# A change to a kernel

A Trainium2 kernel in raw Bass. Each change is traced through the code before it is run; then its result is given, and at the end why.

## The inputs

From the reference program:

~~~python
kernel_name = 'mk_xattn_ffn_d4_seqx_r4_22c72f'
~~~

The reference program's inputs, by name, type and shape:

~~~text
x: float32 [8, 256, 256]
ctx_768: float32 [8, 256, 192]
mask_BxS2_bf1: bool [8, 256]
L0_xattn_Wq: float32 [256, 256]
L0_xattn_Wk: float32 [192, 256]
L0_xattn_Wv: float32 [192, 256]
L0_xattn_Wo: float32 [256, 256]
L0_ffn_Wr: float32 [256, 8]
L0_ffn_W1: float32 [8, 256, 1024]
L0_ffn_W2: float32 [8, 1024, 256]
L1_xattn_Wv: float32 [128, 256]
L1_xattn_bv: float32 [128]
L1_xattn_Wt: float32 [128, 192]
L1_xattn_bt: float32 [128]
L1_ffn_wqkv: float32 [2, 256, 1536]
L1_ffn_q_scale: float32 [2, 64]
L1_ffn_k_scale: float32 [2, 64]
L1_ffn_wo: float32 [2, 512, 256]
L1_ffn_ln_g: float32 [2, 256]
L1_ffn_ln_b: float32 [2, 256]
L1_ffn_w1: float32 [2, 256, 1364]
L1_ffn_b1: float32 [2, 1364]
L1_ffn_w2: float32 [2, 682, 256]
L1_ffn_b2: float32 [2, 256]
L2_xattn_Wq: float32 [256, 256]
L2_xattn_bq: float32 [256]
L2_xattn_Wk: float32 [192, 256]
L2_xattn_bk: float32 [256]
L2_xattn_Wv: float32 [192, 256]
L2_xattn_bv: float32 [256]
L2_xattn_Wo: float32 [256, 256]
L2_xattn_bo: float32 [256]
L2_xattn_scale: float32 [1]
L2_ffn_Wg: float32 [256, 8]
L2_ffn_W1: float32 [8, 256, 1024]
L2_ffn_b1: float32 [8, 1024]
L2_ffn_W2: float32 [8, 1024, 256]
L2_ffn_b2: float32 [8, 256]
L2_ffn_Ws1: float32 [256, 1024]
L2_ffn_bs1: float32 [1024]
L2_ffn_Ws2: float32 [1024, 256]
L2_ffn_bs2: float32 [256]
L3_xattn_Wq: float32 [256, 256]
L3_xattn_Wk: float32 [192, 256]
L3_xattn_Wv: float32 [192, 256]
L3_xattn_Wo: float32 [256, 256]
L3_xattn_bo: float32 [256]
L3_ffn_router_weight: float32 [16, 256]
L3_ffn_router_bias: float32 [16]
L3_ffn_w_gate: float32 [16, 128, 256]
L3_ffn_w_up: float32 [16, 128, 256]
L3_ffn_w_down: float32 [16, 256, 128]
~~~

## The kernel

This version passes the check below. Parts that the changes do not touch are left out, as marked.

~~~python
from contextlib import ExitStack
import numpy as np
import concourse.bass as bass
from concourse import mybir
F32 = mybir.dt.float32
BF16 = mybir.dt.bfloat16
F32R = mybir.dt.float32r
U8, U32, I32 = mybir.dt.uint8, mybir.dt.uint32, mybir.dt.int32
ALU = mybir.AluOpType
ACT = mybir.ActivationFunctionType
AX_X = mybir.AxisListType.X
ds = bass.ds
P = 128
B, S, D = 8, 256, 256
T = B * S
NT = T // P
KD = D // P
DC = 192
KC = [P, DC - P]
GROUP = 512
NG = T // GROUP
TPG = GROUP // P
EPS = 1e-5
HUGE = 1e30
HEADS, HD, SLOT = 16, 16, 32
# ... lines 26 to 28 left out
SLOT_ROWS = -(-(2 * T // P + E - 1) // 8) * 8 * P
E3, I3, NGRP3, TOPG3, TOPK3, SCALED3 = 16, 128, 4, 2, 4, 2.5
HSIM = 128
DEPTH, LH, LD, WIN = 2, 8, 64, 128
INNER = LH * LD
HID = int(D * 4 * 2 / 3)
HC_FF = -(-HID // P)
HPAD = HC_FF * P
# ... lines 37 to 51 left out
        self.sem, self.base = sem, base
    def __call__(self, n):
        return self.sem, self.base + n
    def spent(self, n):
        self.base += n
class Steps:
    def __init__(self, count, i=0, per=0):
        self.count, self.at, self.n = count, i * per, 0
    def mark(self, ins):
        self.n += 1
        return ins.then_inc(self.count.sem, 1)
    def settle(self, eng):
        eng.wait_ge(*self.count(self.at + self.n))
    def link(self, eng, ins):
        self.mark(ins)
        self.settle(eng)
class Core:
    def __init__(self, nc, ctx, dram):
        self.nc, self.ctx, self.dram, self.counts, self.tensors = nc, ctx, dram, {}, 0
        for names, base in ((SIGNALS, START), (DMA_SIGNALS, 0)):
            for name in names:
                self.counts[name] = Signal(ctx.enter_context(nc.semaphore(name)), base)
        self.x = self.sb("x_res", [P, NT, D])
        self.xT = self.sb("xn_T", [P, KD, T])
        self.xn = self.sb("xn_tok", [P, NT, D])
        self.ctxT = self.sb("ctx_T", [P, 2, T])
        self.eye = self.sb("eye", [P, 3 * P])
        self.ident = self.eye[:, P:2 * P]
        self.stats = self.sb("x_stats", [P, NT, 2, 3])
        self.ones = self.sb("ones", [P, P])
        self.half = self.sb("pow_half", [P, 2, P])
        self.zero = self.sb("zero", [P, 1, D])
        self.ps = ctx.enter_context(nc.psum_tensor("ps", [P, 8, 512], F32))
    def sb(self, name, shape, dt=F32, ctx=None):
        self.tensors += 1
# ... lines 87 to 92 stand in the diff
        def raise_signals(eng, quarter):
            for name in SIGNALS[quarter::4]:
# ... lines 95 to 97 left out
        def _(dve):
            raise_signals(dve, 0)
        @block.tensor
        def _(pe):
            raise_signals(pe, 1)
        @block.scalar
        def _(act):
            raise_signals(act, 2)
        @block.gpsimd
        def _(pool):
            raise_signals(pool, 3)
            nc.gpsimd.memset(c.ones[:], 1.0).then_inc(set_up.sem, 1)
            nc.gpsimd.memset(c.half[:, 0], 0.5).then_inc(set_up.sem, 1)
            nc.gpsimd.memset(c.half[:, 1], -0.5).then_inc(set_up.sem, 1)
            nc.gpsimd.memset(c.zero[:], 0.0).then_inc(set_up.sem, 1)
            pool.sem_inc(set_up.sem, START)
            pool.wait_ge(*set_up(4))
# ... lines 115 to 119 left out
        def _(sp):
            sp.dma_start(c.dram["out"], c.x[:]).then_inc(stored.sem, 16)
            sp.wait_ge(*stored(16))
    stored.spent(16)
NORM_GROUPS = ((0, 4), (4, NT))
def tile_stats(c, t):
    tile = c.x[:, t] if isinstance(t, int) else c.x[:, ds(t, 1)].squeeze(1)
    stats = c.stats[:, t] if isinstance(t, int) else c.stats[:, ds(t, 1)].squeeze(1)
    return c.nc.vector.bn_stats(stats.rearrange("p a b -> p (a b)"), tile)
# ... lines 129 to 135 left out
        diff, scaled, both, square = self.diff[at], self.scaled[at], self.sum[at], self.square[at]
# ... lines 137 to 142 left out
def norm_phase(c, transposed=True, fetch=None):
    nc, ctx = c.nc, ExitStack()
    stepped, variance, powered = c.sig("dve_step"), c.sig("variance"), c.sig("powered")
    normed, turned, put = c.sig("normed"), c.sig("turned"), c.sig("xT_put")
    RING = 4
    count = [0]
    with ctx:
        def sb(name, shape):
            return c.sb("ln_" + name, shape, ctx=ctx)
        rstd, var = sb("rstd", [P, NT]), sb("var", [P, NT])
        moments = Moments(c, sb, [P, NT])
        block = ctx.enter_context(nc.Block(no_gpsimd_drain=True))
        @block.vector
        def _(dve):
            step = Steps(stepped)
            for lo, hi in NORM_GROUPS:
                st, at = c.stats[:, lo:hi], (slice(None), slice(lo, hi))
# ... lines 160 to 170 left out
        def _(pool):
            for n, (lo, hi) in enumerate(NORM_GROUPS):
                pool.wait_ge(*variance(n + 1))
                nc.gpsimd.tensor_tensor(rstd[:, lo:hi], var[:, lo:hi], c.half[:, 1, lo:hi], ALU.pow
                                        ).then_inc(powered.sem, 1)
            pool.wait_ge(*powered(len(NORM_GROUPS)))
        if fetch:
            @block.sync
            def _(sp):
                fetch(sp)
# ... lines 181 to 186 stand in the diff
                    pe.wait_ge(*normed(t + 1))
                    for k in range(KD):
# ... lines 189 to 194 stand in the diff
                    act.wait_ge(*turned(t + 1))
                    nc.scalar.copy(c.xT[:, :, t * P:(t + 1) * P],
                                   c.ps[:, t % RING, 0:D].rearrange("p (k t) -> p k t", k=KD)).then_inc(put.sem, 1)
    stepped.spent(count[0])
    for sgn, n in ((variance, len(NORM_GROUPS)), (powered, len(NORM_GROUPS)), (normed, NT)):
        sgn.spent(n)
# ... lines 201 to 203 left out
def shifted_norm_phase(c, z, zstats, w_in, affine, fetch):
    nc, ctx = c.nc, ExitStack()
# ... lines 206 to 209 left out
    normed, turned, put = c.sig("normed"), c.sig("turned"), c.sig("xT_put")
    RING, H = 4, D // 2
    S_BANK, R_BANK, F_BANK = 5, 6, 5
    count = [0]
    with ctx:
        def sb(name, shape):
            return c.sb("sn_" + name, shape, ctx=ctx)
        half, var = sb("half", [P, 2, NT, 2]), sb("var", [P, NT])
# ... lines 218 to 220 left out
        block = ctx.enter_context(nc.Block(no_gpsimd_drain=True))
        @block.vector
        def _(dve):
# ... lines 224 to 230 left out
            at = (slice(None), slice(None))
# ... lines 232 to 251 left out
        def _(pool):
            for n, (lo, hi) in enumerate(NORM_GROUPS):
                pool.wait_ge(*variance(n + 1))
                nc.gpsimd.tensor_tensor(mr[:, 1, lo:hi], var[:, lo:hi], c.half[:, 1, lo:hi], ALU.pow
                                        ).then_inc(powered.sem, 1)
            pool.wait_ge(*powered(len(NORM_GROUPS)))
        @block.sync
        def _(sp):
            fetch(sp)
        @block.tensor
# ... lines 262 to 267 stand in the diff
            nc.tensor.matmul(to, down, by_pair[:, :, :, :, 1], start=True, stop=False)
# ... lines 269 to 274 stand in the diff
                pe.wait_ge(*powered(n + 1))
                nc.tensor.matmul(out[:, :, lo:hi], raise_, rows[:, :, lo:hi], start=True, stop=False)
                nc.tensor.matmul(out[:, :, lo:hi, 0], wrap_up, rows[0:32, :, lo:hi, 1], start=False, stop=True
                                 ).then_inc(raised.sem, 1)
            for t in range(NT):
                if t >= RING:
                    pe.wait_ge(*put(t - RING + 1))
                pe.wait_ge(*normed(t + 1))
                for k in range(KD):
# ... lines 284 to 289 stand in the diff
        @block.scalar
        def _(act):
            act.wait_ge(*w_in(16))
            def put_half(dst, src, k):
                return nc.scalar.activation(dst, src, ACT.Identity, scale=affine[:, 0, k:k + 1], bias=affine[:, 1, k:k + 1])
            for t in range(NT):
# ... lines 296 to 298 left out
                put_half(c.xT[:, 1, t * P + 1:t * P + 1 + n], c.ps[:, t % RING, P:P + n], 1).then_inc(put.sem, 1)
# ... lines 300 to 302 left out
    for sgn, n in ((halves, 1), (shifted, 1), (variance, len(NORM_GROUPS)), (powered, len(NORM_GROUPS)),
                   (raised, len(NORM_GROUPS)), (raised_put, len(NORM_GROUPS)), (normed, NT), (turned, NT), (put, NT),
                   (first_set, 1), (first_made, 1)):
        sgn.spent(n)
def xattn_phase(c, tag, masked=False, scale=0.25, biased=False, scale_in=False):
    nc, ctx, dram = c.nc, ExitStack(), c.dram
# ... lines 309 to 312 left out
    (loaded, mstep, k_proj, k_put, k_rest, q_proj, q_put, q_rest, stepped, variance, powered, normed, turned, x_put, v_proj, v_put, scored, max_put, max_turned, topped, scored_T, exped, weighed, o_put, o_turned, inverted, o_normed, on_turned, on_put, y_done, y_added, bias_added) = (
        c.sig(n) for n in names)
# ... lines 315 to 319 left out
    PAIRS, HALF, CH, HPCH, SLOTS = HEADS // 2, HEADS // 2, 4, 4, 8
# ... lines 321 to 324 left out
    count = [0]
    ROWS_M = 3 * HD + masked
    MAX_AT = ROWS_M
    ROWS_S = ROWS_M + 1
    K_LOADS = 6 + 2 * masked
    with ctx:
        def sb(name, shape, dt=F32):
            return c.sb("xa_" + name, shape, dt, ctx)
# ... lines 333 to 356 left out
        block = ctx.enter_context(nc.Block(no_gpsimd_drain=True))
        S_BANK, M_BANK, O_BANK, Y_BANK, W_BANK = 0, 3, 5, 6, 7
# ... lines 359 to 394 left out
                sp.dma_start(c.ctxT[:, :, lo:hi], dram["ctxT"][:, :, lo:hi]).then_inc(ctx_in[0].sem, 16)
                lo, hi = GROUPS[0]
                sp.dma_start(c.x[:, lo:hi], dram["x"][:, lo:hi]).then_inc(x_in[0].sem, 16)
                sp.dma_start(c.eye[:], dram["ident"]).then_inc(ident_in.sem, 16)
# ... lines 399 to 450 left out
                sp.dma_start(c.ctxT[:, :, lo:hi], dram["ctxT"][:, :, lo:hi]).then_inc(ctx_in[1].sem, 16)
# ... lines 452 to 471 left out
        def _(pe):
# ... lines 473 to 553 left out
            def weigh(b, ch):
                pe.wait_ge(*exped(HEADS * b + HPCH * (ch + 1)))
                pe.wait_ge(*o_put(CH * b + ch))
                if ch == 0:
                    pe.wait_ge(*v_put(b + 1))
# ... lines 559 to 575 left out
            def turn_back(b):
                pe.wait_ge(*o_normed(2 * b + 2))
                pe.wait_ge(*topped(min(2 * b + 5, 2 * B)))
                for k in range(KD):
                    for qt in range(2):
                        ins = nc.tensor.transpose(c.ps[:, Y_BANK, k * S + qt * P:k * S + (qt + 1) * P],
                                                  on[:, qt, k * P:(k + 1) * P], c.ident[:])
                ins.then_inc(on_turned.sem, 1)
            def output(b):
                pe.wait_ge(*on_put(b + 1))
                for qt in range(2):
                    for k in range(KD):
# ... lines 588 to 603 stand in the diff
                if k == 2:
                    pe.wait_ge(*loaded(16 * n_loads))
                    project_values(0)
                elif k == 4:
                    turn_maxima(0, 0)
                elif k == 5:
# ... lines 610 to 615 stand in the diff
                    if k == 0:
                        turn_maxima(b, 1)
# ... lines 618 to 651 left out
        def _(act):
            bank = c.ps[:, W_BANK].rearrange("p (c t) -> p c t", c=KD)
# ... lines 654 to 891 left out
    for sgn in (variance, powered):
# ... lines 893 to 900 left out
        for sgn in (mask_in, ident_in, *ctx_in, *x_in):
# ... lines 902 to 904 left out
    for sgn in (k_sent, q_sent):
# ... lines 906 to 912 left out
    for sgn, n in ((k_proj, 1), (k_put, 1), (k_rest, 1), (q_proj, 1), (q_put, 1), (q_rest, 1),
                   (normed, 1), (turned, 1), (x_put, 1), (v_proj, 1), (v_put, 1), (scored, HEADS),
                   (max_put, HEADS), (max_turned, 2), (topped, 2), (scored_T, HEADS), (exped, HEADS), (weighed, CH),
                   (o_put, CH), (o_turned, 2), (inverted, 2), (o_normed, 2), (on_turned, 1), (on_put, 1), (y_done, 1),
                   (y_added, 1)):
# ... lines 918 to 937 left out
        ins = nc.tensor.transpose(c.ps[:, lg_bank, t * n:(t + 1) * n], lgT[0:n, t * P:(t + 1) * P],
                                  c.ident[0:n, 0:n])
    ins.then_inc(made.sem, 1)
def softmax_router(c, tag, top, weights, slots, rows_back, firsts, passed=None, shared=None):
    nc, ctx = c.nc, ExitStack()
    loaded, made, copied, step_s = c.sig("weights_in"), c.sig("logits"), c.sig("logitsT_put"), c.sig("dve_step")
    shifted, exped, chosen, counted = c.sig("shifted"), c.sig("exped"), c.sig("chosen"), c.sig("counted")
    with ctx:
        def sb(name, shape):
            return c.sb("ro_" + name, shape, F32, ctx)
# ... lines 948 to 952 left out
        before, run = sb("before", [P, 2, NT, E]), sb("run", [P, NT, E])
# ... lines 954 to 956 left out
        count = [0]
        def fetch(sp):
            sp.dma_start(wr[:], c.dram[tag + "wr"]).then_inc(loaded.sem, 16)
            sp.dma_start(upto[:], c.dram["upto"]).then_inc(loaded.sem, 16)
            sp.dma_start(own_row[:], c.dram["own_row"]).then_inc(loaded.sem, 16)
            for dst, name in ((tri, "tri8"), (edges, "tile_edges")):
                sp.dma_start(dst[:], c.dram[name].partition_broadcast(P)).then_inc(loaded.sem, 16)
            if shared:
                shared.fetch(sp)
        norm_phase(c, fetch=fetch)
        block = ctx.enter_context(nc.Block(no_gpsimd_drain=True))
# ... lines 968 to 981 left out
        def _(act):
            for g in range(NG):
                act.wait_ge(*made(g + 1))
                nc.scalar.copy(lgT[0:E, g * GROUP:(g + 1) * GROUP], c.ps[0:E, g % 2, :]).then_inc(copied.sem, 1)
            act.wait_ge(*shifted(1))
            nc.scalar.activation(pr[:].rearrange("p t e -> p (t e)"), v[:].rearrange("p t e -> p (t e)"),
                                 ACT.Exp).then_inc(exped.sem, 1)
            if shared:
                shared.activate(act, 0)
# ... lines 991 to 1066 left out
    for sgn in (shifted, exped, chosen, counted):
# ... lines 1068 to 1070 left out
def dispatch_phase(c, tag, top, slots, passed, xgT, load, shared=None):
    nc, ctx = c.nc, ExitStack()
    PART = 4
# ... lines 1074 to 1076 left out
    turned, put, passing = c.sig("turned"), c.sig("xT_put"), c.sig("dve_step")
    with ctx:
        xg = c.sb("di_rows", [P, 2, PART, D], ctx=ctx)
        block = ctx.enter_context(nc.Block(no_gpsimd_drain=True))
        @block.gpsimd
        def _(pool):
            pool.wait_ge(*zeroed(16 * B))
            for t in range(NT):
                for n in range(top):
                    nc.gpsimd.indirect_dma_start(c.dram["rows_in"], bass.IndirectOffsetOnAxis(slots[:, n, t:t + 1], 0),
                                                 c.xn[:, t], None).then_inc(sent.sem, 16)
            pool.wait_ge(*sent(16 * top * NT))
# ... lines 1089 to 1118 left out
        def _(act):
            if shared:
                with act.Fori(1, NG) as g:
                    shared.activate(act, g)
            with act.Fori(0, parts // 2) as i:
                for s in range(2):
                    act.wait_ge(*turned(2 * i + s + 1))
                    nc.scalar.copy(xgT[:, ds((2 * i + s) * PART, PART)].rearrange("p a k t -> p (a k t)"),
                                   c.ps[:, 6 * s:6 * s + 2].rearrange("p b n -> p (b n)")).then_inc(put.sem, 1)
        @block.vector
        def _(dve):
            if shared:
                with dve.Fori(1, NG) as g:
                    shared.add(dve, g)
            else:
                with dve.Fori(0, NT) as t:
                    xt = c.x[:, ds(t, 1)].squeeze(1)
                    nc.vector.scalar_tensor_tensor(xt, c.xn[:, ds(t, 1)].squeeze(1), passed[:, ds(t, 1)], xt, ALU.mult,
                                                   ALU.add).then_inc(passing.sem, 1)
# ... lines 1138 to 1154 left out
    def fetch(self, sp):
        for dst, name in ((self.w1, "w1s"), (self.w2, "w2s"), (self.b1, "b1s"), (self.b2[:], "b2s")):
            sp.dma_start(dst, self.c.dram["L2f_" + name]).then_inc(self.w_in.sem, 16)
# ... lines 1158 to 1192 left out
    def spent(self):
        self.w_in.spent(64)
        self.h_done.spent(FC * NG)
        self.h_put.spent(FC * NG)
        self.y_done.spent(TPG * NG)
        self.y_added.spent(TPG * NG)
def expert_phases(c, tag):
    nc, ctx, first = c.nc, ExitStack(), tag == "L0f_"
    top = 1 if first else 2
    tiles = tile_count(top)
    loads = 2 if first else 4
    QUART = NT // 4
    w_in, h_done, h_put = [c.sig("even_expert_in"), c.sig("odd_expert_in")], c.sig("h_done"), c.sig("h_put")
    y_done, y_put, summed = c.sig("y_done"), c.sig("y_put"), c.sig("y_added")
    out_stored, back = c.sig("tile_stored"), [c.sig(f"quarter{q}_back") for q in range(4)]
    with ctx:
# ... lines 1209 to 1229 left out
        block = ctx.enter_context(nc.Block(no_gpsimd_drain=True))
# ... lines 1231 to 1233 left out
        def experts(eng, body, after=None, pairs=(0, E // 2)):
# ... lines 1235 to 1243 left out
        def for_spare_tiles(eng, signals):
            used = eng.value_load(firsts[0:1, E:E + 1], min_val=0, max_val=tiles)
            with eng.Fori(used, tiles):
                for sgn, n in signals:
                    eng.wait_ge(*sgn(used * n))
                    eng.sem_inc(sgn.sem, n)
# ... lines 1250 to 1263 left out
        def _(pe):
            def ffn(n, par, pair):
# ... lines 1266 to 1276 left out
                    ins = nc.tensor.matmul(c.ps[:, 4, 0:D], h[:, f], w2[:, par, f], start=(f == 0),
                                           stop=(f == FC - 1))
# ... lines 1279 to 1284 stand in the diff
                for f in range(FC):
                    if not first and f == 0:
                        act.wait_ge(*w_in[par](pair * 16 * loads + 16 * loads))
                    act.wait_ge(*h_done(FC * n + f + 1))
                    nc.scalar.activation(h[:, f], c.ps[:, f % 4, 0:P], ACT.Relu if first else ACT.Silu,
                                         bias=0.0 if first else b1[:, par, f:f + 1]).then_inc(h_put.sem, 1)
            experts(act, activate)
            for_spare_tiles(act, [(h_put, FC)])
        @block.vector
        def _(dve):
# ... lines 1295 to 1305 left out
            for t in range(NT):
                if t % QUART == 0:
                    dve.wait_ge(*back[t // QUART](16 * top * QUART))
                xt = c.x[:, t]
                for n in range(top):
                    got = xgT[:, t].rearrange("p k t -> p (k t)") if n else c.xn[:, t]
                    if n:
                        dve.wait_ge(*summed(top * t + n))
                    nc.vector.scalar_tensor_tensor(xt, got, weights[:, n, t:t + 1], xt, ALU.mult, ALU.add
                                                   ).then_inc(summed.sem, 1)
# ... lines 1316 to 1318 left out
        def _(pool):
            pool.wait_ge(*out_stored(16 * tiles))
            for t in range(NT):
                for n in range(top):
                    got = xgT[:, t].rearrange("p k t -> p (k t)") if n else c.xn[:, t]
                    nc.gpsimd.indirect_dma_start(got, None, c.dram["rows_out"][0:tiles * P],
                                                 bass.IndirectOffsetOnAxis(rows_back[:, n, t:t + 1], 0)
                                                 ).then_inc(back[t // QUART].sem, 16)
            for q in range(4):
                pool.wait_ge(*back[q](16 * top * QUART))
# ... lines 1329 to 1338 left out
def route_groups(dve, nc, step, q, between):
# ... lines 1340 to 1372 left out
    HALF = NT // 2
    shape = [P, HALF, n, n]
    for half in range(2):
        at = slice(half * HALF, (half + 1) * HALF)
# ... lines 1377 to 1395 left out
        def sb(name, shape):
            return c.sb("gr_" + name, shape, F32, ctx)
        n, per = E3, E3 // NGRP3
        self.wr, self.cw = sb("wr", [P, KD, n]), sb("cw", [P, NT, n])
        self.tri4, self.tri16, self.bias = sb("tri4", [P, per, per]), sb("tri16", [P, n, n]), sb("bias", [P, 1, n])
# ... lines 1401 to 1404 left out
def grouped_layer(c):
    nc, ctx = c.nc, ExitStack()
    loaded, made, copied, step_s = c.sig("weights_in"), c.sig("logits"), c.sig("logitsT_put"), c.sig("dve_step")
# ... lines 1408 to 1412 left out
    UP = KD * I3
    WE = 2 * UP + D
    LG_BANK, PARKED, FIRST_JOIN = 7, 3, 4
    count = [0]
    with ctx:
# ... lines 1418 to 1424 left out
        def fetch(sp):
            sp.dma_start(q.wr[:], c.dram["L3f_wr"]).then_inc(loaded.sem, 16)
            sp.dma_start(w[:, 0], c.dram["L3f_w"][0]).then_inc(w_in[0].sem, 16)
            sp.dma_start(q.bias[:], c.dram["L3f_bias"].partition_broadcast(P)).then_inc(loaded.sem, 16)
            sp.dma_start(q.tri4[:], c.dram["tri4"].partition_broadcast(P)).then_inc(loaded.sem, 16)
            sp.dma_start(q.tri16[:], c.dram["tri16"].partition_broadcast(P)).then_inc(loaded.sem, 16)
            sp.dma_start(w[:, 1], c.dram["L3f_w"][1]).then_inc(w_in[1].sem, 16)
        norm_phase(c, fetch=fetch)
        block = ctx.enter_context(nc.Block(no_gpsimd_drain=True))
# ... lines 1434 to 1450 left out
        def _(sp):
            with sp.Fori(0, E3 // 2 - 1) as i:
                for par in range(2):
                    e = 2 * i + par
                    sp.wait_ge(*w_rest(e + 1))
                    sp.dma_start(w[:, par], c.dram["L3f_w"][ds(e + 2, 1)].squeeze(0)).then_inc(w_in[par].sem, 16)
# ... lines 1457 to 1562 left out
        def _(dve):
# ... lines 1564 to 1569 left out
            def expert(e, par, more, parks):
                if parked(e):
                    return
                for g in range(NG):
# ... lines 1574 to 1587 left out
                    if parks:
                        dve.wait_ge(*y_added((n + 1) * TPG))
                        t = n - (FIRST_JOIN if parks == (0, 1) else FIRST_JOIN + 4) * NG
                        xt = c.x[:, ds(t, 1)].squeeze(1)
                        for m, a in enumerate(parks):
                            if m:
                                dve.wait_ge(*joined(2 * t + m))
                            nc.vector.scalar_tensor_tensor(xt, park[a][:, ds(t, 1)].squeeze(1),
                                                           q.cw[:, ds(t, 1), a],
                                                           xt, ALU.mult, ALU.add).then_inc(joined.sem, 1)
# ... lines 1598 to 1612 left out
    for sgn in w_in:
        sgn.spent(16 * E3 // 2)
    for sgn in (w_lead, w_rest):
        sgn.spent(E3)
    for sgn in (h_done, gated, h_put, h_lead, h_rest):
        sgn.spent(NG * E3)
    y_done.spent(TPG * NG * E3)
# ... lines 1620 to 1704 stand in the diff
    names = ("weights_in", "dve_step", "z_staged", "h_turned", "h_put", "qkv_done", "squared", "v_put", "sq_summed",
             "rooted", "lengthed", "q_rotated", "k_rotated", "qk_turned", "qk_put", "pool_step", "dve_pair")
    (loaded, step_s, z_staged, h_turned, h_put, qkv_done, squared, v_put, summed, rooted, lengthed, q_rot, k_rot,
     qk_turned, qk_put, pool_s, pair_s) = (c.sig(n) for n in names)
    HC = INNER // P
    HALF = LD // 2
    with ctx:
        def sb(name, shape):
            return c.sb("lp_" + name, shape, F32, ctx)
# ... lines 1714 to 1716 left out
        sq, ss = sb("sq", [P, 2 * INNER]), sb("ss", [P, 2, 2 * LH])
        root, rn = sb("root", [P, 2, 2 * LH]), sb("rn", [P, 2, 2 * LH])
        block = ctx.enter_context(nc.Block(no_gpsimd_drain=True))
        SETUP = 6
        @block.sync
        def _(sp):
            sp.dma_start(gain[:], dram["L1f_gain"][d].partition_broadcast(P)).then_inc(loaded.sem, 16)
            sp.dma_start(rope[:], dram["rope"]).then_inc(loaded.sem, 16)
            fetch(sp)
# ... lines 1726 to 1756 left out
        def _(pe):
# ... lines 1758 to 1765 left out
            def project(i, tt):
                pe.wait_ge(*h_put(i + 1))
                pe.wait_ge(*lengthed(2 * i + max(tt - 1, 0)) if tt else lengthed(2 * i - 1))
                pe.wait_ge(*v_put(2 * i) if tt else v_put(2 * i - 1))
                for n in range(3):
                    for k in range(KD):
                        ins = nc.tensor.matmul(c.ps[:, 3 * tt + n, :], hs[:, k, tt * P:(tt + 1) * P],
                                               wqkv[:, k, n * INNER:(n + 1) * INNER],
                                               start=(k == 0), stop=(k == KD - 1))
                ins.then_inc(qkv_done.sem, 1)
            def turn_qk(i, tt, rows_put):
                pe.wait_ge(*q_rot(2 * i + tt + 1))
                pe.wait_ge(*k_rot(2 * i + tt + 1))
                for side in range(2):
                    n = 4 * i + 2 * tt + side
                    pe.wait_ge(*qk_put(n - 1))
# ... lines 1782 to 1792 left out
            with pe.Fori(1, B - 1) as i:
                project(i, 0)
                turn_qk(i - 1, 0, i + 1)
                project(i, 1)
                turn_rows(i + 1, qk_put(4 * i - 2))
                turn_qk(i - 1, 1, i + 2)
            project(B - 1, 0)
# ... lines 1800 to 1806 stand in the diff
            def put_rows(i):
                act.wait_ge(*h_turned(i + 1))
# ... lines 1809 to 1811 left out
            def take(i, tt, between=None):
                act.wait_ge(*qkv_done(2 * i + tt + 1))
                act.wait_ge(*summed(2 * i + tt))
                nc.scalar.activation(sq[:], c.ps[:, 3 * tt:3 * tt + 2, :].rearrange("p a b -> p (a b)"),
                                     ACT.Square).then_inc(squared.sem, 1)
                if between is not None:
                    put_rows(between)
                nc.scalar.copy(v[:, ds(2 * i + tt, 1)].squeeze(1), c.ps[:, 3 * tt + 2, :]).then_inc(v_put.sem, 1)
                act.wait_ge(*summed(2 * i + tt + 1))
                nc.scalar.activation(root[:, tt], ss[:, tt], ACT.Sqrt).then_inc(rooted.sem, 1)
            def put_qk(i, tt):
                for side, dst in ((0, qT), (1, kT)):
                    act.wait_ge(*qk_turned(4 * i + 2 * tt + side + 1))
                    nc.scalar.copy(dst[:, :, ds((2 * i + tt) * P, P)],
                                   c.ps[:, 7 - side, :].rearrange("p (h t) -> p h t", h=HC)).then_inc(qk_put.sem, 1)
# ... lines 1827 to 1876 left out
    for sgn, n in ((z_staged, 1), (h_turned, 1), (h_put, 1), (qkv_done, 2), (squared, 2), (v_put, 2), (summed, 2),
                   (rooted, 2), (lengthed, 2), (q_rot, 2), (k_rot, 2), (qk_turned, 4), (qk_put, 4)):
        sgn.spent(B * n)
def local_weighing(c, d, z, zstats, qT, kT, v, wo, mask, w, w_in):
    nc, ctx, dram = c.nc, ExitStack(), c.dram
# ... lines 1882 to 1884 left out
     weighed, o_put, y_done, added) = (c.sig(n) for n in names)
    HC = INNER // P
    AHEAD = 4
    with ctx:
        def sb(name, shape, dt=F32):
            return c.sb("lw_" + name, shape, dt, ctx)
# ... lines 1891 to 1893 left out
        mx, nm, rs = sb("mx", [P, LH, 2]), sb("nm", [P, LH, 2]), sb("rs", [P, LH, 2])
        rec, ot = sb("rec", [P, LH, 2]), sb("ot", [P, HC, S])
        vst = c.xT[:, 0, 0:2 * INNER].rearrange("p (t n) -> p t n", t=2)
        block = ctx.enter_context(nc.Block(no_gpsimd_drain=True))
# ... lines 1898 to 1904 left out
        def _(sp):
            sp.dma_start(w[:], dram["L1f_w1"][d]).then_inc(w_in.sem, 16)
        @block.gpsimd
        def _(pool):
            with pool.Fori(0, B) as i:
                for hc in range(HC):
                    pool.wait_ge(*scored(LH * (i - 1) + 2 * hc + 2))
                    nc.gpsimd.tensor_copy(qst[:, hc], qT[:, hc, ds(i * S, S)])
                    nc.gpsimd.tensor_copy(kst[:, hc], kT[:, hc, ds(i * S, S)]).then_inc(q_staged.sem, 1)
                pool.wait_ge(*weighed(LH // 2 * i))
                nc.gpsimd.tensor_copy(vst[:], v[:, ds(2 * i, 2)]).then_inc(v_staged.sem, 1)
            pool.wait_ge(*q_staged(HC * B))
# ... lines 1917 to 1922 stand in the diff
                pe.wait_ge(*q_staged(HC * i + hc + 1))
                pe.wait_ge(*exped(LH * i + h + 1 - AHEAD))
                bank = c.ps[:, 1 + h % AHEAD, :]
                nc.tensor.matmul(bank[:, 0:3 * WIN], identb[:], maskb[:], start=True, stop=False)
                nc.tensor.matmul(bank[:, 0:WIN], qst[r:r + LD, hc, 0:WIN], kst[r:r + LD, hc, 0:WIN],
# ... lines 1928 to 1937 left out
            def weigh(i, hc):
                pe.wait_ge(*p_put(LH * i + 2 * hc + 2))
                if hc == 0:
                    pe.wait_ge(*v_staged(i + 1))
                    pe.wait_ge(*o_put(2 * i))
                    pe.wait_ge(*added(2 * i))
# ... lines 1944 to 1980 left out
        def _(act):
            def weights(i, h):
                act.wait_ge(*negated(LH * i + h + 1))
                act.wait_ge(*p_turned(LH * i + h + 1 - AHEAD))
                for n, (lo, hi) in enumerate(SPLIT):
                    ins = nc.scalar.activation(pr[:, h % AHEAD, lo:hi], c.ps[:, 1 + h % AHEAD, lo:hi], ACT.Exp,
                                               bias=nm[:, h, n:n + 1], accum_out=rs[:, h, n:n + 1])
                ins.then_inc(exped.sem, 1)
            def put(i, h):
# ... lines 1990 to 2067 left out
    for sgn, n in ((q_staged, HC), (v_staged, 1), (scored, LH), (topped, LH), (negated, LH), (exped, LH),
                   (inverted, LH), (p_normed, LH), (p_turned, LH), (p_put, LH), (weighed, LH // 2), (o_put, 2),
                   (y_done, 1), (added, 2)):
        sgn.spent(B * n)
def local_attention(c, d, z, zstats, w, w_in):
    with ExitStack() as ctx:
# ... lines 2074 to 2076 left out
        def fetch(sp):
            sp.dma_start(wo[:], c.dram["L1f_wo"][d]).then_inc(c.sig("output_weights_in").sem, 16)
            sp.dma_start(mask[:], c.dram["window"]).then_inc(c.sig("output_weights_in").sem, 16)
# ... lines 2080 to 2083 left out
def local_ff(c, d, z, zstats, w1, w1_in, last):
    nc, ctx, dram = c.nc, ExitStack(), c.dram
    loaded, affine_in, joined = c.sig("weights_in"), c.sig("affine_in"), c.sig("x_joined")
    h_done, gated, h_put = c.sig("h_done"), c.sig("gated"), c.sig("h_put")
    y_done, added = c.sig("y_done"), c.sig("y_added")
    with ctx:
        def sb(name, shape):
            return c.sb("lf_" + name, shape, F32, ctx)
        w2 = sb("w2", [P, HC_FF, D])
        b1, b2, affine = sb("b1", [P, 2, HC_FF]), sb("b2", [1, D]), sb("affine", [P, 2, KD])
        def fetch(sp):
            sp.dma_start(affine[:], dram["L1f_affine"][d]).then_inc(affine_in.sem, 16)
            for dst, name in ((b1, "b1"), (w2, "w2"), (b2, "b2")):
                sp.dma_start(dst[:], dram["L1f_" + name][d]).then_inc(loaded.sem, 16)
# ... lines 2098 to 2106 left out
        block = ctx.enter_context(nc.Block(no_gpsimd_drain=True))
# ... lines 2108 to 2118 left out
        def _(pe):
            def rise(g, s, f):
# ... lines 2121 to 2124 left out
                for side in range(2):
                    for a, (wp, xp) in enumerate(((w1h, xh), (w1h, xl), (w1l, xh))):
                        for k in range(KD):
                            at = side * HPAD + f * P
# ... lines 2129 to 2132 left out
            def group(g, s, more):
# ... lines 2134 to 2139 left out
                pe.wait_ge(*added(TPG * g))
                for tt in range(TPG):
                    rows = slice(tt * P, (tt + 1) * P)
                    nc.tensor.matmul(c.ps[:, 4 + tt, 0:D], c.ones[0:1, :], b2[:], start=True, stop=False)
                    for f in range(NH):
                        for a, (hp, wp) in enumerate(((hh, w2h), (hl, w2h), (hh, w2l))):
# ... lines 2146 to 2151 stand in the diff
        def _(act):
            def lead_x(g):
                cols = slice(g * GROUP, (g + 1) * GROUP)
                nc.scalar.copy(xh[:, :, cols], c.xT[:, :, cols]).then_inc(x_lead.sem, 1)
            def group(g, s, more):
                for f in range(NH):
# ... lines 2158 to 2160 left out
                    nc.scalar.activation(gs[:, f % 2], c.ps[:, 2 * (f % 2) + 1, :], ACT.Gelu,
                                         bias=b1[:, 1, f:f + 1]).then_inc(gated.sem, 1)
# ... lines 2163 to 2175 left out
        def _(pool):
# ... lines 2177 to 2185 left out
            for g in range(NG):
                cols = slice(g * GROUP, (g + 1) * GROUP)
# ... lines 2188 to 2226 left out
            def _(sp):
                sp.wait_ge(*w_rest(NH))
                sp.dma_start(w1[:], dram["L1f_wqkv"][d + 1]).then_inc(c.sig("local_weights_in").sem, 16)
    w1_in.spent(16)
    loaded.spent(48)
    for sgn in (x_lead, x_rest):
        sgn.spent(NG)
    for sgn in (w_lead, w_rest):
        sgn.spent(NH + 1)
    for sgn in (h_done, gated, h_put, h_lead, h_rest):
# ... lines 2237 to 2241 left out
def local_transformer(c):
    with ExitStack() as ctx:
# ... lines 2244 to 2246 left out
        def fetch(sp):
            sp.dma_start(w[:], c.dram["L1f_wqkv"][0]).then_inc(w_in.sem, 16)
        norm_phase(c, transposed=False, fetch=fetch)
# ... lines 2250 to 2292 left out
    half = np.arange(0, LD, 2, dtype=f4)
# ... lines 2294 to 2299 left out
    for side, s in ((0, scale * f4(QK_SCALE)), (1, f4(1.0) / scale)):
# ... lines 2301 to 2304 left out
def _program(nc, dram, stages):
    with ExitStack() as ctx:
        c = Core(nc, ctx, dram)
        load_phase(c)
# ... lines 2309 to 2315 stand in the diff
            lambda: xattn_phase(c, "L3x_", biased=True),
# ... lines 2317 to 2321 left out
def _chunked(a, rows=P):
# ... lines 2323 to 2356 left out
    for name, rows in (("rows_in", SLOT_ROWS + T), ("rows_out", SLOT_ROWS)):
# ... lines 2358 to 2364 left out
~~~

## The check

Each version is built for the chip and then run in the instruction-level simulator with its race detector on. The run must end, and the outputs must be finite and agree with the reference within bounds. A version can fail by a data race, a semaphore race, a deadlock, NaN or inf, wrong values, a read of memory that it has not written, or a refusal by the build. The simulator fills memory that was never written with NaN and refuses most reads of bytes that still belong to an earlier tile.

## Change 1, to the kernel above

~~~diff
--- before.py
+++ after.py
@@ -87,6 +87,10 @@
         return (ctx or self.ctx).enter_context(self.nc.sbuf_tensor(f"{name}_{self.tensors}", shape, dt))
     def sig(self, name):
         return self.counts[name]
+    def keep_busy(self, n, bank, wide=3):
+        for _ in range(n):
+            self.nc.tensor.matmul(self.ps[:, bank, 0:wide * P], self.ones[:],
+                                  self.ones[:].unsqueeze(1).to_broadcast([P, wide, P]), start=True, stop=True)
 def load_phase(c):
     nc, set_up = c.nc, c.sig("set_up")
     with nc.Block() as block:
@@ -181,6 +185,7 @@
         if transposed:
             @block.tensor
             def _(pe):
+                c.keep_busy(1, 7)
                 for t in range(NT):
                     if t >= RING:
                         pe.wait_ge(*put(t - RING + 1))
@@ -189,6 +194,7 @@
                         ins = nc.tensor.transpose(c.ps[:, t % RING, k * P:(k + 1) * P], c.xn[:, t, k * P:(k + 1) * P],
                                                   c.ident[:])
                     ins.then_inc(turned.sem, 1)
+                    c.keep_busy(1, 7, 1)
             @block.scalar
             def _(act):
                 for t in range(NT):
@@ -262,6 +268,7 @@
         def _(pe):
             down, wrap_down = c.eye[:, P - 1:2 * P - 1], c.eye[96:P, 2 * P - 1:3 * P - 1]
             raise_, wrap_up = c.eye[:, P + 1:2 * P + 1], c.eye[0:32, 1:P + 1]
+            c.keep_busy(3, 4)
             pe.wait_ge(*halves(1))
             by_pair = half[:].rearrange("p a (b t) h -> p a b t h", t=2)
             to = c.ps[:, S_BANK, 0:2 * NT].rearrange("p (a b t) -> p a b t", a=2, t=2)
@@ -269,6 +276,7 @@
             nc.tensor.matmul(to[:, :, :, 1], wrap_down, by_pair[96:P, :, :, 0, 1], start=False, stop=True
                              ).then_inc(shifted.sem, 1)
             rows = mr[:].rearrange("p a (b t) -> p a b t", t=2)
+            c.keep_busy(2, 4)
             for n, (lo, hi) in enumerate(NORM_GROUPS):
                 out = c.ps[:, R_BANK + n, 0:2 * NT].rearrange("p (a b t) -> p a b t", a=2, t=2)
                 lo, hi = lo // 2, hi // 2
@@ -284,6 +292,7 @@
                     ins = nc.tensor.transpose(c.ps[:, t % RING, k * P:(k + 1) * P], zn[:, t, k * P:(k + 1) * P],
                                               c.ident[:])
                 ins.then_inc(turned.sem, 1)
+                c.keep_busy(1, 4, 1)
             pe.wait_ge(*first_set(1))
             nc.tensor.matmul(c.ps[:, F_BANK, 0:B], c.ones[0:1, :], first[:], start=True, stop=True
                              ).then_inc(first_made.sem, 1)
@@ -588,16 +597,24 @@
                         ins = nc.tensor.matmul(c.ps[:, Y_BANK, qt * D:(qt + 1) * D], onT[:, k, qt * P:(qt + 1) * P],
                                                wo[:, k], start=(k == 0), stop=(k == KD - 1))
                 ins.then_inc(y_done.sem, 1)
+            c.keep_busy(6, S_BANK)
             pe.wait_ge(*kw_in(16))
             if masked:
                 pe.wait_ge(*ctx_in[0](16))
+                c.keep_busy(4, S_BANK)
             project_keys(0)
+            c.keep_busy(2, S_BANK)
             turn_rows(0)
+            c.keep_busy(2, S_BANK)
             pe.wait_ge(*scaled(SCALES))
             project_queries(0)
+            c.keep_busy(2, S_BANK)
             project_keys(1)
+            c.keep_busy(2, S_BANK)
             turn_rows(1)
+            c.keep_busy(2, S_BANK)
             project_queries(1)
+            c.keep_busy(8, S_BANK)
             pe.wait_ge(*rows_set(16 * 2 * (1 + masked)))
             for k in range(STEPS):
                 step(-1, k)
@@ -610,6 +627,8 @@
                     project_keys(2)
                 elif k == 7:
                     turn_rows(2)
+                else:
+                    c.keep_busy(1, S_BANK)
             for b in range(B):
                 for k in range(STEPS):
                     step(b, k)
@@ -1279,6 +1298,8 @@
                 ins.then_inc(y_done.sem, 1)
             experts(pe, ffn)
             for_spare_tiles(pe, [(h_done, FC), (y_done, 1)])
+            pe.wait_ge(*back[2](16 * top * QUART))
+            c.keep_busy(8, 0)
         @block.scalar
         def _(act):
             def activate(n, par, pair):
@@ -1620,85 +1641,124 @@
     y_added.spent(TPG * NG * E3)
 def similarity_phase(c):
     nc, ctx = c.nc, ExitStack()
-    loaded, staged, projected, put = c.sig("weights_in"), c.sig("ctx_staged"), c.sig("qk_proj"), c.sig("qk_put")
-    squared, summed, rooted = c.sig("squared"), c.sig("sq_summed"), c.sig("rooted")
+    loaded, projected = c.sig("weights_in"), c.sig("qk_proj")
+    squared, summed, rooted, inverted, spread = (c.sig(n) for n in ("squared", "sq_summed", "rooted", "inverted",
+                                                                    "spread"))
     dotted, added, step_s = c.sig("y_done"), c.sig("y_added"), c.sig("dve_step")
+    H = B // 2
+    count = [0]
     with ctx:
         def sb(name, shape):
             return c.sb("si_" + name, shape, F32, ctx)
         w, b = sb("w", [P, 2, KD, HSIM]), sb("b", [P, 2])
-        vt, sq = sb("vt", [P, 2, 2, S]), sb("sq", [P, 2, 2 * S])
-        nrm = sb("nrm", [1, 2, 2 * S])
-        r = sb("r", [P, 2, 2 * S])
-        block = ctx.enter_context(nc.Block(no_gpsimd_drain=True))
-        H = B // 2
-        @block.sync
-        def _(sp):
+        vt, sq = sb("vt", [P, B, 2, S]), sb("sq", [P, 2, 2 * S])
+        nrm, inv = sb("nrm", [P, B, 2, 2]), sb("inv", [P, B, 2, 2])
+        diag, r = sb("diag", [P, 2, 2, P]), sb("r", [P, 2, 2, S])
+        def fetch(sp):
             sp.dma_start(w[:], c.dram["L1x_w"]).then_inc(loaded.sem, 16)
             sp.dma_start(b[:], c.dram["L1x_b"]).then_inc(loaded.sem, 16)
+        norm_phase(c, fetch=fetch)
+        block = ctx.enter_context(nc.Block(no_gpsimd_drain=True))
+        SUM_BANK, DOT_BANK, ROW_BANK = 2, 4, 6
         @block.tensor
         def _(pe):
+            def project(s):
+                bank = c.ps[:, s % 2, :]
+                pe.wait_ge(*squared(s - 1))
+                cols = slice(s * S, (s + 1) * S)
+                for k in range(KD):
+                    nc.tensor.matmul(bank[:, 0:S], w[:, 0, k], c.xT[:, k, cols], start=(k == 0), stop=(k == KD - 1))
+                for k, rows in enumerate(KC):
+                    ins = nc.tensor.matmul(bank[:, S:2 * S], w[0:rows, 1, k], c.ctxT[0:rows, k, cols],
+                                           start=(k == 0), stop=(k == 1))
+                ins.then_inc(projected.sem, 1)
+            def sum_squares(s):
+                pe.wait_ge(*squared(s + 1))
+                for n in range(4):
+                    ins = nc.tensor.matmul(c.ps[:, SUM_BANK + s // H, 4 * (s % H) + n:4 * (s % H) + n + 1],
+                                           sq[:, s % 2, n * P:(n + 1) * P], c.ones[:, 0:1], start=True, stop=True)
+                ins.then_inc(summed.sem, 1)
+            def compare(s):
+                pe.wait_ge(*added(s - 1))
+                for qt in range(2):
+                    nc.tensor.matmul(c.ps[:, DOT_BANK + s % 2, qt * S:(qt + 1) * S], vt[:, s, 0, qt * P:(qt + 1) * P],
+                                     vt[:, s, 1], start=True, stop=True)
+                pe.wait_ge(*spread(s + 1))
+                for kt in range(2):
+                    ins = nc.tensor.matmul(c.ps[:, ROW_BANK + s % 2, kt * P:(kt + 1) * P], c.ones[:], diag[:, s % 2, kt],
+                                           start=True, stop=True)
+                ins.then_inc(dotted.sem, 1)
             pe.wait_ge(*loaded(32))
-            with pe.Fori(0, H) as i:
-                for s in range(2):
-                    bank = c.ps[:, s, :]
-                    pe.wait_ge(*squared(2 * i))
-                    cols = ds((2 * i + s) * S, S)
-                    for k in range(KD):
-                        nc.tensor.matmul(bank[:, 0:S], w[:, 0, k], c.xT[:, k, cols], start=(k == 0),
-                                         stop=(k == KD - 1))
-                    for k, rows in enumerate(KC):
-                        ins = nc.tensor.matmul(bank[:, S:2 * S], w[0:rows, 1, k], c.ctxT[0:rows, k, cols],
-                                               start=(k == 0), stop=(k == 1))
-                    ins.then_inc(projected.sem, 1)
-                for s in range(2):
-                    pe.wait_ge(*squared(2 * i + s + 1))
-                    pe.wait_ge(*rooted(2 * i))
-                    nc.tensor.matmul(c.ps[0:1, 2 + s, :], c.ones[:, 0:1], sq[:, s], start=True, stop=True
-                                     ).then_inc(summed.sem, 1)
-                for s in range(2):
-                    pe.wait_ge(*added(2 * i))
-                    for qt in range(2):
-                        nc.tensor.matmul(c.ps[:, 6 + s, qt * S:(qt + 1) * S], vt[:, s, 0, qt * P:(qt + 1) * P],
-                                         vt[:, s, 1], start=True, stop=True)
-                    pe.wait_ge(*rooted(2 * i + s + 1))
-                    for qt in range(2):
-                        ins = nc.tensor.matmul(c.ps[:, 4 + s, qt * S:(qt + 1) * S], nrm[:, s, qt * P:(qt + 1) * P],
-                                               nrm[:, s, S:2 * S], start=True, stop=True)
-                    ins.then_inc(dotted.sem, 1)
+            project(0)
+            for s in range(1, H):
+                project(s)
+                sum_squares(s - 1)
+            project(H)
+            sum_squares(H - 1)
+            for s in range(H):
+                if s + 1 < H:
+                    project(H + s + 1)
+                sum_squares(H + s)
+                compare(s)
+            c.keep_busy(5, 3)
+            for s in range(H, B):
+                compare(s)
         @block.scalar
         def _(act):
             act.wait_ge(*loaded(32))
-            with act.Fori(0, H) as i:
-                for s in range(2):
-                    act.wait_ge(*projected(2 * i + s + 1))
-                    for side in range(2):
-                        part = c.ps[:, s, side * S:(side + 1) * S]
-                        nc.scalar.activation(vt[:, s, side], part, ACT.Identity, bias=b[:, side:side + 1])
-                        ins = nc.scalar.activation(sq[:, s, side * S:(side + 1) * S], part, ACT.Square,
-                                                   bias=b[:, side:side + 1])
-                    ins.then_inc(squared.sem, 1)
-                for s in range(2):
-                    act.wait_ge(*summed(2 * i + s + 1))
-                    nc.scalar.activation(nrm[:, s], c.ps[0:1, 2 + s, :], ACT.Sqrt).then_inc(rooted.sem, 1)
+            for s in range(B):
+                act.wait_ge(*projected(s + 1))
+                act.wait_ge(*summed(s - 1))
+                for side in range(2):
+                    part = c.ps[:, s % 2, side * S:(side + 1) * S]
+                    nc.scalar.activation(vt[:, s, side], part, ACT.Identity, bias=b[:, side:side + 1])
+                    ins = nc.scalar.activation(sq[:, s % 2, side * S:(side + 1) * S], part, ACT.Square,
+                                               bias=b[:, side:side + 1])
+                ins.then_inc(squared.sem, 1)
+                if s % H == H - 1:
+                    half = s // H
+                    act.wait_ge(*summed(s + 1))
+                    nc.scalar.activation(nrm[:, half * H:(half + 1) * H].rearrange("p s v t -> p (s v t)"),
+                                         c.ps[:, SUM_BANK + half, 0:4 * H], ACT.Sqrt).then_inc(rooted.sem, 1)
+        @block.gpsimd
+        def _(pool):
+            for s in range(B):
+                pool.wait_ge(*inverted(s // H + 1))
+                pool.wait_ge(*dotted(s - 1))
+                for kt in range(2):
+                    ins = nc.gpsimd.tensor_scalar(diag[:, s % 2, kt], c.ident, inv[:, s, 1, kt:kt + 1], None, ALU.mult)
+                ins.then_inc(spread.sem, 1)
+            pool.wait_ge(*spread(B))
         @block.vector
         def _(dve):
-            with dve.Fori(0, H) as i:
-                for s in range(2):
-                    step = Steps(step_s, 2 * i + s, 3)
-                    dve.wait_ge(*dotted(2 * i + s + 1))
-                    dve.wait_ge(*added(2 * i))
-                    step.link(dve, nc.vector.tensor_scalar(r[:, s], c.ps[:, 4 + s, :], 1e-8, None, ALU.max))
-                    step.link(dve, nc.vector.reciprocal(r[:, s], r[:, s]))
-                    step.link(dve, nc.vector.tensor_tensor(r[:, s], r[:, s], c.ps[:, 6 + s, :], ALU.mult))
-                    xt = c.x[:, ds(2 * (2 * i + s), 2)].rearrange("p t d -> p (t d)")
-                    nc.vector.tensor_tensor(xt, xt, r[:, s], ALU.add).then_inc(added.sem, 1)
-                    dve.wait_ge(*added(2 * i + s + 1))
-                    for t in range(2):
-                        tile_stats(c, 2 * (2 * i + s) + t)
+            step = Steps(step_s)
+            for s in range(B):
+                if s % H == 0:
+                    half = s // H
+                    at = slice(half * H, (half + 1) * H)
+                    dve.wait_ge(*rooted(half + 1))
+                    step.link(dve, nc.vector.tensor_scalar(nrm[:, at], nrm[:, at], 1e-18, None, ALU.max))
+                    nc.vector.reciprocal(inv[:, at], nrm[:, at]).then_inc(inverted.sem, 1)
+                    dve.wait_ge(*inverted(half + 1))
+                dve.wait_ge(*dotted(s + 1))
+                dve.wait_ge(*added(s - 1))
+                rs = r[:, s % 2].rearrange("p a n -> p (a n)")
+                for qt in range(2):
+                    step.mark(nc.vector.tensor_scalar(r[:, s % 2, qt], c.ps[:, ROW_BANK + s % 2, 0:S],
+                                                      inv[:, s, 0, qt:qt + 1], 1e8, ALU.mult, ALU.min))
+                step.settle(dve)
+                step.link(dve, nc.vector.tensor_tensor(rs, rs, c.ps[:, DOT_BANK + s % 2, :], ALU.mult))
+                xt = c.x[:, 2 * s:2 * s + 2].rearrange("p t d -> p (t d)")
+                nc.vector.tensor_tensor(xt, xt, rs, ALU.add).then_inc(added.sem, 1)
+                dve.wait_ge(*added(s + 1))
+                for t in range(2):
+                    tile_stats(c, 2 * s + t)
+            count[0] = step.n
     loaded.spent(32)
-    step_s.spent(3 * B)
-    for sgn in (projected, squared, summed, rooted, dotted, added):
+    step_s.spent(count[0])
+    for sgn in (rooted, inverted):
+        sgn.spent(2)
+    for sgn in (projected, squared, summed, spread, dotted, added):
         sgn.spent(B)
 def local_projections(c, d, z, qT, kT, v, t1, t2, wqkv, w_in, fetch):
     nc, ctx, dram = c.nc, ExitStack(), c.dram
@@ -1800,7 +1860,11 @@
             turn_qk(B - 2, 0, B)
             project(B - 1, 1)
             turn_qk(B - 2, 1, B)
+            pe.wait_ge(*lengthed(2 * B - 1))
+            pe.wait_ge(*v_put(2 * B - 1))
+            c.keep_busy(7, 0)
             turn_qk(B - 1, 0, B)
+            c.keep_busy(6, 0)
             turn_qk(B - 1, 1, B)
         @block.scalar
         def _(act):
@@ -1917,6 +1981,7 @@
             pool.wait_ge(*v_staged(B))
         @block.tensor
         def _(pe):
+            c.keep_busy(2, 0)
             pe.wait_ge(*pair_s(2))
             def score(i, h):
                 r, hc = LD * (h % 2), h // 2
@@ -2146,6 +2211,7 @@
                             ins = nc.tensor.matmul(c.ps[:, 4 + tt, 0:D], hp[:, slot(s, f), rows], wp[:, f], start=False,
                                                    stop=(f == NH - 1 and a == 2))
                     ins.then_inc(y_done.sem, 1)
+            c.keep_busy(8, 4)
             rise(0, 0, 0)
             groups(pe, group)
         @block.scalar
@@ -2309,7 +2375,7 @@
         layers = [
             lambda: xattn_phase(c, "L0x_", masked=True),
             lambda: expert_phases(c, "L0f_"),
-            lambda: (norm_phase(c), similarity_phase(c)),
+            lambda: similarity_phase(c),
             lambda: local_transformer(c),
             lambda: xattn_phase(c, "L2x_", biased=True, scale_in=True),
             lambda: expert_phases(c, "L2f_"),
~~~

### Trace

1. The diff, in order.
- `keep_busy` is new: n matmuls of `self.ones` into `self.ps[:, bank, 0:wide*P]`, 384 columns by default, `start=True, stop=True`, with no wait and no increment.
- `norm_phase`: it writes bank 7 before the loop and after each tile.
- `shifted_norm_phase`: it writes bank 4 at three places.
- `xattn_phase`: it writes S_BANK = 0 between projections, and in an `else` of the `step(-1, k)` loop.
- `expert_phases`: PE waits on `back[2]`, then writes bank 0.
- `similarity_phase`: rewritten and unrolled, with `norm_phase(c, fetch=fetch)` moved inside. Banks are 0/1 projections, 2/3 sums, 4/5 dots, 6/7 row scales. New signal uses are `inverted` and `spread`, and one `keep_busy(5, 3)` is added.
- `local_projections`: two waits, then bank 0 filler.
- `local_weighing`: bank 0 filler. `local_ff`: bank 4 filler.
- `_program`: the separate `norm_phase(c)` call before `similarity_phase` goes.

2. Is `keep_busy` legal in itself? The output is 384 fp32, 1536 bytes of a 2 KiB bank. `ones` is SBUF [128,128], stationary, and its broadcast is the moving operand with 384 elements, under 512. Its writer is the Pool memset in `load_phase`, a Block before all of these, with `pool.wait_ge(*set_up(4))`. The operand is closed; each bank needs its own check, because the Trainium skill's PSUM page says that a TensorE write and another engine's access in one bank and quadrant collide.

3. In `norm_phase` the ring is `t % RING`, banks 0 to 3, and ACT reads only those, so bank 7 has no other printed user. In `shifted_norm_phase` the ring is 0 to 3, S_BANK and F_BANK are 5, and R_BANK + n is 6 and 7. Bank 4 is free there.

4. In `xattn_phase`, is bank 0 live during the fillers? The constants are `S_BANK, M_BANK, O_BANK, Y_BANK, W_BANK = 0, 3, 5, 6, 7`, and the `_(act)` projection view uses W_BANK. The filler branch runs at k = 0, 1, 3 and 6, before batch 0's main loop. `step`, `project_keys` and `turn_rows` are left out, so their banks cannot be settled; nothing printed puts a bank-0 reader there.

5. In `expert_phases`, ACT reads `c.ps[:, f % 4, 0:P]`, bank 0 included, then increments `h_put`. Pool starts gathering only after `out_stored(16 * tiles)`, and `back[2]` reaches `16 * top * QUART` only from those gathers. The store of each used tile follows the tile's output, which follows its `h` reads. Eight fillers into bank 0 therefore come after every ACT read of it. The wait is for the full count of that semaphore, whose total is the same number, so no partial DMA count satisfies it.

6. `local_projections`: bank 0 belongs to `3 * tt + n` with tt = 0, n = 0. Its last fill is `project(B-1, 0)`; ACT squares it, and DVE may read it on the way to `lengthed` and the rotations. The new waits are `lengthed(2B-1)` and `v_put(2B-1)`, the same pair that `project(i, 0)` uses before overwriting banks 0 to 2: `lengthed(2 * i - 1)` at i = B. They cover the same reuse. `local_weighing` score banks are `1 + h % AHEAD`, 1 to 4, and the bank 0 filler at its head precedes the rest of the phase's PE work. `local_ff` bank 4 is filled before `rise(0, 0, 0)`, and the first product into it comes later on the same PE queue, with `start=True`.

7. `similarity_phase`, projections. `project(s)` waits `squared(s - 1)`: for s = 2 index 0 is done, so bank 0 is free; for s = 7 index 5 is done, so bank 1 is free. ACT writes `sq[:, s % 2]` after `summed(s - 1)`; at s = 2 that is sum 0. PE order is project 0, project 1, sum 0, project 2, sum 1, project 3, sum 2, project 4, sum 3. ACT at s = 3 increments `squared` before waiting for `summed(4)`, so sum 3 can go. No cycle appears.

8. Sums: `SUM_BANK + s // H`, column `4*(s % H)+n`. H = 4, so bank 2 takes s = 0..3 and bank 3 takes s = 4..7, columns 0 to 15. Does each `start=True` spoil earlier columns? The PSUM page says that it clears bits, not data, and every group is one matmul, so the data stand.

9. The comparison side. `compare(s)` waits `added(s - 1)`, so DVE has finished with banks 4/5 and 6/7 of s-2. Pool waits `inverted(s // H + 1)` and `dotted(s - 1)` before rewriting `diag[:, s % 2]`, whose reader was compare s-2. Pool operands are SBUF only. DVE's second product reads one PSUM operand. `r[:, s % 2]` is rewritten after `added(s - 1)`. These close.
The signal list holding `spread` is left out; its presence cannot be judged.

10. What of `c.keep_busy(5, 3)`? It writes bank 3, columns 0:384, after the loop over s in 0..3. The last trip is s = 3: no project, `sum_squares(7)`, then `compare(3)`. Bank 3 columns 0:16 now hold the second half's sums. Their reader is ACT at s = 7: `act.wait_ge(*summed(s + 1))`, then `nc.scalar.activation(nrm[...], c.ps[:, SUM_BANK + half, 0:4 * H], ACT.Sqrt).then_inc(rooted.sem, 1)` with half = 1, which is bank 3.

11. Does PE wait for that Sqrt before the filler? Its waits after sum 7 are `added(2)` and `spread(4)`. `added(2)` is DVE finishing index 1, behind `rooted(1)` only. `spread(4)` is Pool finishing index 3, behind `inverted(1)` and `dotted(2)`. `squared(8)`, taken by sum 7, is incremented before the Sqrt on ACT. No chain reaches `rooted(2)`; the first is `spread(5)` through `inverted(2)` in `compare(4)`, after the filler. So the five writes and ACT's read of columns 0:16 have no order between them. If the write lands first, each sum reads 128, which would also make values wrong.

12. SBUF growth is `vt` from 4 to 16 KiB per partition plus small tiles, in a phase whose other tiles are a few KiB. In `norm_phase` its `fetch` fills `w` and `b`, and PE and ACT wait `loaded(32)`.

13. Forecast: the unordered pair is PE writing bank 3 against ACT's Sqrt reading bank 3. The missing order holds on every schedule, so a race detector should report it; wrong sums would be a later effect of the same fault. The hidden xattn banks and hidden signal list are lesser unknowns.

Verdict before the run: it fails with a data race (chance of passing: 5 in 100).

### Result

The version failed with a data race.

~~~text
PsumBankConflict: PSUM bank conflict (core 0): Activation READ(ps) and the earlier PE WRITE(ps) both use PSUM bank 3, partitions 0-31, and nothing orders them: the earlier instruction is PE instruction #1809 and engine Activation is only synchronized with PE instructions through #1800.
Prior Instruction I-4935 :  PE Matmult out=[dt.float32@ps_set+1536:[[4096, 128], [1, 384]]] in=[dt.float32@ones_7_set:[[128, 128], [0, 3], [1, 128]], dt.float32@ones_7_set:[[128, 128], [1, 128]]] start_tensor_calc=True stop_tensor_calc=True tile_size=(128, 128) tile_position=(0, 0) 
Current Instruction I-5014 : ACT Activation wait:S[sq_summed]>=16 out=[dt.float32@si_nrm_88_set+16:[[32, 128], [1, 16]]] in=[dt.float32@ps_set+1536:[[4096, 128], [1, 16]], 0, 1, 0] func=ActivationFunctionType.Sqrt  update:S[rooted]++1
~~~

## Trying a fix

Step 11 found this fault. PE #1809, I-4935, writes 384 columns at ps+1536, bank 3: a filler of `c.keep_busy(5, 3)`. I-5014 is ACT's second-half Sqrt, after sq_summed reaches 16, over the same bank; Activation is synchronized with PE only through #1800.

~~~diff
--- before.py
+++ after.py
@@ -1701,5 +1701,5 @@
                 sum_squares(H + s)
                 compare(s)
-            c.keep_busy(5, 3)
+            c.keep_busy(5, 0)
             for s in range(H, B):
                 compare(s)
~~~

Bank 0 last holds `project(6)`. ACT reads it before `squared(7)`, and PE has already waited for `squared(8)` in `sum_squares(7)`. The fillers keep their place before `compare(4)` and bring no count, wait or space. Bank 3 keeps its sums until the Sqrt. What remains is that later phases, with fillers in banks 0, 4 and 7 beside partly hidden lines, were not reached by this run. Chance of passing: 88 in 100.

The patched version passed the check.

The pass confirms that bank 0 is free at the filler and that the later phases, now reached, satisfy the check; the patched version was not run on a chip. The patch cures the fault: the five fillers stay before `compare(4)`, no wait is added, and nothing of the change is given up. The printed code shows no other place to mend. Step 4's left-out lines passed in the simulator but remain unread.

## Why change 1 failed

The rule that decides the case is in the Trainium skill's PSUM page: two engines may not access one bank and quadrant at once, whichever columns they use. Before the change PE had no filler here, and its next write to a sum bank waited for `rooted(2 * i)`, so the Sqrt had already read it. A chip would be exposed too: an overlap raises an error and can spoil the read, and fillers that land before the read replace the sums without any overlap. Neither was tried on a chip.

The trace in hindsight. The forecast was right. Steps 10 and 11 decided it, by matching the columns of the filler with those of the Sqrt and walking PE's waits `added(2)` and `spread(4)`, and the `squared(8)` before them.

Step 4 rested on left-out lines: `step`, `project_keys`, `turn_rows` and the value of STEPS. Step 5 took the order of stores after tile output from unprinted lines, and step 9 left the place of `spread` in the signal list open. The failing run got as far as the reported read, and the patched version has all of these and passed the same check, which settles them for the simulator only. The alternative of wrong sums in step 11 is not run.

To carry over. When filler matmuls are added to keep PE busy, check that every other engine's access to the chosen PSUM bank and quadrants is ordered before or after the fillers, and that no filler overwrites a result that is still to be read; a bank whose matmul group is finished may still await its evacuation.
